# A change to a kernel

A Trainium2 kernel in raw Bass. Each change is traced through the code before it is run; then its result is given, and at the end why.

## The inputs

From the reference program:

~~~python
kernel_name = 'mk_xattn_ffn_d2_seqx_r8_27bf2f'
~~~

The reference program's inputs, by name, type and shape:

~~~text
x: float32 [4, 256, 128]
ctx_1024: float32 [4, 256, 128]
L0_xattn_Wq: float32 [128, 128]
L0_xattn_bq: float32 [128]
L0_xattn_Wk: float32 [128, 128]
L0_xattn_bk: float32 [128]
L0_xattn_Wv: float32 [128, 128]
L0_xattn_bv: float32 [128]
L0_xattn_Wo: float32 [128, 128]
L0_xattn_bo: float32 [128]
L0_ffn_gate_w1: float32 [128, 128]
L0_ffn_gate_b1: float32 [128]
L0_ffn_gate_w2: float32 [8, 128]
L0_ffn_gate_b2: float32 [8]
L0_ffn_W1: float32 [512, 128]
L0_ffn_b1: float32 [512]
L0_ffn_W2: float32 [128, 512]
L0_ffn_b2: float32 [128]
L0_ffn_TW1: float32 [8, 512, 128]
L0_ffn_Tb1: float32 [8, 512]
L0_ffn_TW2: float32 [8, 128, 512]
L0_ffn_Tb2: float32 [8, 128]
L1_xattn_wq_w: float32 [128, 1024]
L1_xattn_wq_b: float32 [1024]
L1_xattn_wk_w: float32 [128, 1024]
L1_xattn_wk_b: float32 [1024]
L1_xattn_wv_w: float32 [128, 1024]
L1_xattn_wv_b: float32 [1024]
L1_xattn_mk: float32 [1, 128, 1024]
L1_xattn_mv: float32 [1, 128, 1024]
L1_xattn_wo_w: float32 [1024, 128]
L1_xattn_wo_b: float32 [128]
L1_ffn_Wr: float32 [128, 8]
L1_ffn_router_bias: float32 [8]
L1_ffn_Wg: float32 [4, 128, 64]
L1_ffn_Wu: float32 [4, 128, 64]
L1_ffn_Wd: float32 [4, 64, 128]
L1_ffn_conv_w: float32 [4, 1, 128]
L1_ffn_conv_b: float32 [128]
~~~

## The kernel

This version passes the check below. Parts that the changes do not touch are left out, as marked.

~~~python
from contextlib import ExitStack
import numpy as np
import concourse.bass as bass
from concourse import mybir
F32 = mybir.dt.float32
BF16 = mybir.dt.bfloat16
ALU = mybir.AluOpType
ACT = mybir.ActivationFunctionType
AX = mybir.AxisListType
P = 128
B, S, D = 4, 256, 128
T = B * S
NT = T // P
TB = S // P
H = 16
DK0 = D // H
DK1 = 64
MEM = 128
KT1 = (S + MEM) // P
E, F = 8, 512
J = P // E
FC = F // P
EM, EI = 4, 64
KC = 4
EPS = 1e-5
BF16_ONES = float(np.array(0x3F803F80, np.uint32).view(np.float32))
CUBIC = 0.044715
SETS = 4
ROWS0 = P // SETS
PACK = {}
def _pack(name, *widths):
    at = 0
    for key, w in widths:
        PACK[key] = (name, at, w)
        at += w
    return at
N_EARLY = _pack("early", ("wk0", D), ("wv0", D), ("wq0", D), ("ident", P), ("bk0", 1), ("bq0", 1),
                ("gb1", 1), ("gb2", 1), ("b1", FC), ("bq1", H // 2), ("bk1", H // 2), ("convw", KC))
N_LATE = _pack("late", ("wo0", D), ("pick", 2 * 32), ("gw1", D), ("gw2", P),
               ("delta", J), ("w1", F), ("w2", FC * D), ("tb1", F), ("tb2", D), ("wgu", 2 * EM * EI),
               ("wd", 2 * D), ("wr", E), ("before", E * E))
ROWS = {}
_at = 0
for _k, _w in (("bv0", D), ("bo0", D), ("b2", D), ("bo1", D), ("convb", D), ("rb", E), ("bv1", H * DK1)):
# ... lines 45 to 50 stand in the diff
    def small(kind, key, readers, banks):
        units.append((kind, key, (banks[ring[0] % len(banks)],), readers))
        ring[0] += 1
    def double(kind, key, readers, banks):
        ring[0] += ring[0] % 2
        at = ring[0] % len(banks)
        units.append((kind, key, banks[at:at + 2], readers))
        ring[0] += 2
    def two(kind, key, readers, banks):
        at = ring[0] % len(banks)
        units.append((kind, key, (banks[at], banks[(at + 1) % len(banks)]), readers))
        ring[0] += 2
    def step(kind, key, engines="v"):
        units.append((kind, key, (), engines))
    def place(todo, banks):
        for kind, key, readers in todo:
            if readers in ("", "A"):
                step(kind, key, "a" if readers else "v")
            elif kind == "a1":
                double(kind, key, readers, banks)
            else:
                small(kind, key, readers, banks)
    everything, wide, narrow0, narrow1 = tuple(range(8)), (0, 1, 2, 3, 4, 5), (4, 5, 6, 7), (0, 1, 7)
# ... lines 74 to 91 left out
    def scores(b, g):
        for u in (2 * g, 2 * g + 1):
            at = 2 * (u % 2)
# ... lines 95 to 118 left out
        for key in due[:-1]:
            two("a0", key, "v", narrow0)
        scores(b, g)
        for key in due[-1:]:
# ... lines 123 to 188 left out
    pairs = H // 2
    for c in range(pairs):
        for qt in range(TB):
            double("a1", (0, c, qt), "v", wide)
        place(beside[c], wide)
        if c + 2 < pairs:
            small("q1", (0, c + 2), "a", wide)
    step("parts1", (0,))
    for c in range(3):
        small("q1", (1, c), "a", wide)
    small("t1", (0,), "v", wide)
# ... lines 200 to 224 stand in the diff
        spare = narrow1 if b == B - 1 else narrow1[2:]
        if nb < B:
            double("a1", (nb, nc_, 0), "v", narrow1[:2])
        units.append(("s1", (b, hp), (2, 3, 4, 5), "a"))
        if nb < B:
            double("a1", (nb, nc_, 1), "v", narrow1[:2])
        if hp == pairs - 1 and b + 1 < B:
            step("parts1", (b + 1,))
        if n:
            after(n - 1)
# ... lines 235 to 255 stand in the diff
        place([(kind, (B - 1,), readers)] if kind == "pass" else
              [(kind, (t,), readers) for t in range(NT - TB, NT)], everything)
    return units
def xattn_ffn_kernel(nc, x, ctx_t, early, late, rows, tw1, tw2, wq1, wk1, wv1, wo1, mem_k, mem_v, out):
    units = schedule()
    index, count, read_count, when_read = {}, {}, {}, {}
    last_of_bank, before = {}, []
    for kind, key, banks, readers in units:
        count[kind] = count.get(kind, 0) + 1
        index[kind, key] = (count[kind], banks)
        before.append([last_of_bank.get(k) for k in banks])
        reads = len(banks) if kind == "a0" else 1
        for who in readers or "v":
            read_count[kind, who] = read_count.get((kind, who), 0) + reads
# ... lines 270 to 273 left out
    with ExitStack() as ctx:
        def sb(name, shape, dt=F32):
            return ctx.enter_context(nc.sbuf_tensor(name, shape, dt))
        sems = {}
        def sem(name):
            if name not in sems:
                sems[name] = ctx.enter_context(nc.semaphore(name))
            return sems[name]
        psum = ctx.enter_context(nc.psum_tensor("psum", [P, 8, 512], F32))
        scores1 = psum[:, 2:6, :].rearrange("p (j b) n -> p j (b n)", j=2)[:, :, 0:KT1 * S]
        r_q = sb("r_q", [P, 2 * H * S])
# ... lines 285 to 287 left out
        r_w = sb("r_w", [P, 6144])
        r_v = sb("r_v", [P, NT * H * DK1])
        tw_sb = [r_q[:, i * 4096:(i + 1) * 4096] for i in (1, 0)]
        pairs, keys = H // 2, S + MEM
# ... lines 292 to 300 left out
        wq1_sb, wk1_sb, wv1_sb, wo1_sb = (r_w[:, i * 1024:(i + 1) * 1024] for i in range(4))
        pick_max = r_w[:, 4096:4096 + pairs * P // 2].bitcast(BF16).rearrange("p (c m) -> p c m", c=pairs)
# ... lines 303 to 305 left out
        ct1 = [r_o[:, i * 2048:(i + 1) * 2048].rearrange("p (c s) -> p c s", c=H // 2) for i in range(2)]
        ff_u = [r_o[:, b * 1024:(b + 1) * 1024] for b in range(B)]
        ff_y = [r_q[:, 4096 + b * 1024:4096 + (b + 1) * 1024] for b in range(B)]
        sums1 = r_k[:, 6144:8192]
        out_and_sums = r_ko[:, 6144:12288].rearrange("p (n c s) -> p n c s", n=3, s=S)
        inverse1 = r_q[:, 4096:6144].rearrange("p (c s) -> p c s", s=S)
# ... lines 312 to 318 stand in the diff
            "p (t i j) -> p t i j", t=TB, i=E) for i in range(2))
        ctx_sb = sb("ctx_sb", [P, T])
        early_sb = sb("early_sb", [P, N_EARLY])
        late_sb = sb("late_sb", [P, N_LATE])
        rows_sb = sb("rows_sb", [P, N_ROWS])
        def pk(key, p=P):
            name, at, w = PACK[key]
            return (early_sb if name == "early" else late_sb)[0:p, at:at + w]
        xs = [sb("x0_sb", [P, NT, D]), sb("x1_sb", [P, NT, D]), sb("x2_sb", [P, NT, D])]
        xs.append(xs[0])
        xb = xs
        xn = sb("xn", [P, NT, D])
        xt = sb("xt", [P, T])
        stats = sb("stats", [P, NT, 6])
# ... lines 333 to 337 left out
        nm0 = sb("nm0", [P, 3, TB, P])
        bias0 = sb("bias0", [P, SETS, 2])
        ident_bf = sb("ident_bf", [P, P], BF16)
        nm_part1 = sb("nm_part1", [P, TB, 2, DK1], BF16)
        nmt1 = sb("nmt1", [P, 2, S], BF16)
        pick_sum = sb("pick_sum", [P, 2, pairs])
        rden1 = sb("rden1", [P, 2, S])
        rden0 = rden1[:, 0, :]
        ones64 = sb("ones64", [P, DK1])
        hsum = sb("hsum", [P, B])
        gate_relu = rden1[:, 1, :]
        gcol = sb("gcol", [P, B])
        gwide = sb("gwide", [P, B, P])
        gdiag = sb("gdiag", [P, B, J])
# ... lines 352 to 358 stand in the diff
        inverse_rows = nc.dram_tensor("inverse_rows", [2, 2048], F32).ap()
        def row(key):
# ... lines 361 to 369 stand in the diff
            n, banks = index[kind, key]
            eng.wait_ge(sem(kind + "_filled"), n)
            return banks[0]
        def bank(n, cols=slice(0, 512), parts_=slice(0, P)):
            return psum[parts_, n, cols]
# ... lines 375 to 378 left out
        def _(sp):
            sp.dma_start(xs[0][:, 0:TB, :], x_tiles[:, 0:TB, :]).then_inc(sem("x_first_loaded"), 16)
            sp.dma_start(early_sb[:, :], early).then_inc(sem("early_loaded"), 16)
            sp.dma_start(ctx_sb[:, 0:S], ctx_t[:, 0:S]).then_inc(sem("ctx_first_loaded"), 16)
            sp.wait_ge(sem("bias0_cleared"), 1)
            at = PACK["bk0"][1]
            biases = early[:, at:at + 2].rearrange("(g j d) n -> j d g n", j=SETS, d=DK0)
            at = PACK["ident"][1]
            for j in range(SETS):
                rows_ = ROWS0 * j
                sp.dma_start(bias0[rows_:rows_ + DK0, :, :], biases[j]).then_inc(sem("bias0_loaded"), 16)
                sp.dma_start(bias0[rows_ + DK0:rows_ + DK0 + SETS, :, :].rearrange("p g n -> p (g n)"),
                             early[0:2 * SETS:2, at:at + 2 * SETS]).then_inc(sem("bias0_loaded"), 16)
            sp.dma_start(xs[0][:, TB:NT, :], x_tiles[:, TB:NT, :]).then_inc(sem("x_loaded"), 16)
            sp.dma_start(ctx_sb[:, S:T], ctx_t[:, S:T]).then_inc(sem("ctx_loaded"), 16)
            sp.dma_start(rows_sb[:, :], rows.broadcast_to([P, N_ROWS])).then_inc(sem("rows_loaded"), 16)
            sp.dma_start(late_sb[:, :], late).then_inc(sem("late_loaded"), 16)
            sp.dma_start(wv1_sb, wv1).then_inc(sem("wv1_loaded"), 16)
            half = tw_sb[0].shape[1] // 2
            for i, w in enumerate((tw1, tw2)):
                for j in range(2):
                    sp.dma_start(tw_sb[i][:, j * half:(j + 1) * half], w[:, j * half:(j + 1) * half]).then_inc(
                        sem("tw_loaded"), 16)
                if i == 0:
                    sp.dma_start(wk1_sb, wk1).then_inc(sem("wk1_loaded"), 16)
            sp.dma_start(wq1_sb, wq1).then_inc(sem("wq1_loaded"), 16)
            sp.dma_start(wo1_sb, wo1).then_inc(sem("wo1_loaded"), 16)
            for i in range(2):
                sp.wait_ge(sem("s0_filled"), (B - 1 + i) * 8)
                for j in range(2):
                    sp.dma_start(kb[i][j * DK1:(j + 1) * DK1, :, S:keys], mem_k[:, j::2, :]).then_inc(
# ... lines 410 to 430 stand in the diff
                sp.dma_start(out_tiles[:, t, :], xs[1][:, t, :]).then_inc(sem("out_stored"), 16)
            sp.wait_ge(sem("out_stored"), 16 * NT)
        @block.tensor
        def _(pe):
            def matmul(o, w, m, start=True, stop=True):
                return nc.tensor.matmul(o, w, m, start=start, stop=stop, skip_group_check=True)
# ... lines 437 to 446 left out
            def v0_(o, half):
                for t in range(4):
                    at = half * 512 + t * P
                    mm = matmul(bank(o, slice(t * P, (t + 1) * P)), ctx_sb[:, at:at + P], pk("wv0"))
                return mm
            def transposes(layer, o, b):
                pe.wait_ge(sem("xn_ready"), layer * B + b + 1)
# ... lines 454 to 465 left out
            def row_group(u, j):
                at = ROWS0 * (2 * (u % 2) + j)
                return u // 2, slice(at, at + ROWS0)
            def a0(o, b, u):
                for kind in ("q0", "k0"):
                    who = "v" if kind == "q0" and b == 0 else "a"
                    pe.wait_ge(sem(f"{kind}_read_{who}"), when_read[kind, (b, u // 4), who])
# ... lines 473 to 534 left out
            def merge(i, o, k):
# ... lines 536 to 538 left out
                for n in range(8):
                    at = (k * 8 + n) * P if i == 0 else (n * FC + k) * P
# ... lines 541 to 576 left out
            def a1(o, b, c, qt):
                for kind in ("qk",) if b >= 2 else ("q1", "k1"):
                    pe.wait_ge(sem(f"{kind}_read_a"), when_read[kind, (b, c), "a"])
# ... lines 580 to 592 left out
            def s1(o, b, c):
# ... lines 594 to 597 left out
                for j in range(2):
                    matmul(bank(o + 2 * j).rearrange("p (k s) -> p k s", k=2), pick_max[rows_[j], c, :],
                           nmt1[rows_[j], b % 2, :].unsqueeze(1).to_broadcast([DK1, 2, S]), stop=False)
# ... lines 601 to 606 left out
                                    qa[b % 2][rows_[j], c, :], start=False)
                return mm
            def o1(o, b, hp):
                pe.wait_ge(sem("s1_read_a"), pairs * b + hp + 1)
# ... lines 611 to 617 stand in the diff
                        w = v1[:, b * TB + kt] if kt < TB else mem_v_sb
                        matmul(bank(o, out_at, slice(j * DK1, (j + 1) * DK1)), w[:, h * DK1:(h + 1) * DK1],
                               p1[:, (H * b + h) % 4, kt, :], start=(kt == 0), stop=(kt == KT1 - 1))
                pe.wait_ge(sem("key_sum_ready"), pairs * b + hp + 1)
                for j in range(2):
                    mm = matmul(bank(o, sum_at, slice(j * DK1, (j + 1) * DK1)), ones64[:, :],
                                key_sum[:, hp % 2, j, :])
                return mm
# ... lines 626 to 648 stand in the diff
                    mm = nc.tensor.transpose(bank(o, slice(c * P, (c + 1) * P)), hid[t % 2][:, c * P:(c + 1) * P],
                                             ident)
                return mm
# ... lines 652 to 660 stand in the diff
                                pk("wd")[:, c * D:(c + 1) * D], start=False, stop=(c == 1))
                return mm
            emit = {
                "k0": k0, "v0": v0_, "q0": q0, "a0": a0, "t0": t0, "s0": s0, "o0": o0, "d0": d0, "w0": w0,
                "v1": v1_, "k1": k1, "g1": g1, "gc": gc, "mb": mb, "u1": u1, "y1": y1, "q1": q1, "qk": qk, "a1": a1, "t1": t1,
                "s1": s1, "o1": o1, "w1": w1, "rt": rt, "gu": gu, "ht": ht, "f3": f3,
# ... lines 667 to 670 left out
            for (kind, key, banks, _), earlier in zip(units, before):
# ... lines 672 to 678 left out
        def _(act):
            def done(ins, kind):
                return ins.then_inc(sem(kind + "_read_a"), 1)
            act.wait_ge(sem("early_loaded"), 16)
            act.wait_ge(sem("pads_cleared"), 1)
            def spread(to, of):
                nc.scalar.activation(to.rearrange("p g (j r) -> p g j r", j=SETS)[:, :, :, 0:DK0],
                                     of.rearrange("p (g j d) -> p g j d", g=SETS, j=SETS), ACT.Copy).then_inc(
# ... lines 687 to 689 left out
            for kind, key, banks, readers in units:
# ... lines 691 to 693 left out
                if kind in ("k0", "q0"):
                    b, i = key
                    to, bias = (k0_sb, bias0[:, :, 0]) if kind == "k0" else (q0_sb, bias0[:, :, 1])
                    if b == 0:
                        act.wait_ge(sem("bias0_loaded"), 2 * SETS * 16)
                    for j in range(2):
                        g = 2 * i + j
                        ins = nc.scalar.activation(to[:, b, g, :], bank(o, slice(j * S, (j + 1) * S)), ACT.Identity,
                                                   bias=bias[:, g:g + 1])
                    done(ins, kind)
                elif kind in ("xt0", "xt1", "xt2", "xt3"):
                    layer, b = int(kind[2]), key[0]
                    if layer == 1:
                        act.wait_ge(sem("q0_filled"), 2 * (b + 1))
                    if layer == 2:
                        act.wait_ge(sem("u1_filled"), 2 * (b + 1))
# ... lines 710 to 716 stand in the diff
                    if n >= 4:
                        act.wait_ge(sem("o0_filled"), (n - 4) // 2 + 1)
                    nc.scalar.activation(p0[:, n % 4].rearrange("p j k s -> p j (k s)"), psum[:, o:o + 2, :], ACT.Exp,
                                         scale=float(DK0) ** -0.5).then_inc(sem("s0_read_a"), 1)
                elif kind == "o0":
# ... lines 722 to 724 left out
                    nc.scalar.activation(u0[b % 2][:, g * S:(g + 1) * S], bank(o, slice(0, S)),
                                         ACT.Copy).then_inc(sem("o0_read_a"), 1)
# ... lines 727 to 732 left out
                elif kind in ("k1", "q1"):
# ... lines 734 to 738 left out
                    to = (kb if kind == "k1" else qa)[b % 2]
                    bias = pk("bk1" if kind == "k1" else "bq1")
                    done(nc.scalar.activation(to[:, c, 0:S], bank(o, slice(0, S)), ACT.Identity,
                                              bias=bias[:, c:c + 1]), kind)
                elif kind == "qk":
                    b, c = key
                    act.wait_ge(sem("s1_filled"), index["s1", (b - 2, c)][0])
                    nc.scalar.activation(qa[b % 2][:, c, :], bank(o, slice(0, S)), ACT.Identity,
                                         bias=pk("bq1")[:, c:c + 1])
                    done(nc.scalar.activation(kb[b % 2][:, c, 0:S], bank(o, slice(S, 2 * S)), ACT.Identity,
                                              bias=pk("bk1")[:, c:c + 1]), kind)
                elif kind == "u1":
# ... lines 751 to 755 left out
                    for j in range(2):
                        c = 2 * c2 + j
                        of = bank(o, slice(j * S, (j + 1) * S))
                        nc.scalar.activation(ff_u[b][:, c * S:(c + 1) * S], of, ACT.Identity, bias=mb1[:, c, b:b + 1])
                        ins = nc.scalar.activation(ff_y[b][:, c * S:(c + 1) * S], of, ACT.Square,
                                                   bias=mb1_root[:, c, b:b + 1], scale=CUBIC ** 0.5)
                    ins.then_inc(sem("u1_read_a"), 1)
                elif kind == "tanh":
                    b = key[0]
                    act.wait_ge(sem("cubic_ready"), b + 1)
                    nc.scalar.activation(ff_y[b], ff_y[b], ACT.Tanh,
                                         scale=0.7978845608028654).then_inc(sem("tanh_ready"), 1)
                elif kind == "s1":
                    b, c = key
                    n = pairs * b + c
                    if n >= 2:
                        act.wait_ge(sem("o1_filled"), n - 1)
                    elif n == 0:
                        act.wait_ge(sem("y1_filled"), B)
                    at = 2 * (n % 2)
                    nc.scalar.activation(p1[:, at:at + 2].rearrange("p n k s -> p n (k s)"), scores1, ACT.Exp,
                                         scale=float(DK1) ** -0.5).then_inc(sem("s1_read_a"), 1)
                elif kind == "o1":
                    b, c = key
                    if b == 0 and c == 0:
                        act.wait_ge(sem("y1_filled"), B)
                    if b and c == 0:
                        act.wait_ge(sem("sums1_gathered"), 2 * 16 * b)
                    if b >= 2 and c == 0:
                        act.wait_ge(sem("w1_filled"), b - 1)
                    done(nc.scalar.activation(out_and_sums[:, 0:2 + b % 2:1 + b % 2, c, :],
# ... lines 787 to 794 stand in the diff
                        act.wait_ge(sem("gu_read_v"), t - 1)
                    nc.scalar.activation(gu_t[t % 2], bank(o, slice(0, 256)), ACT.Tanh,
                                         scale=0.5).then_inc(sem("gu_read_a"), 1)
                elif kind == "ht":
# ... lines 799 to 801 left out
                    nc.scalar.activation(hidt[t % 2], bank(o, slice(0, 256)), ACT.Copy).then_inc(sem("ht_read_a"), 1)
        @block.gpsimd
        def _(pool):
            steps = [0]
            def then(ins):
                steps[0] += 1
                ins.then_inc(sem("pool_step"), 1)
                pool.wait_ge(sem("pool_step"), steps[0])
# ... lines 810 to 813 left out
            def inverse_root(layer, b):
                if layer * B + b:
                    pool.wait_ge(sem("rstd_ready"), layer * B + b)
                t = slice(b * TB, (b + 1) * TB)
                pool.wait_ge(sem("mv_ready"), layer * B + b + 1)
# ... lines 819 to 830 left out
            pool.wait_ge(sem("early_loaded"), 16)
            spots = ident.rearrange("p (j r n c) -> p j r n c", j=2, n=2, c=pairs)[:, :, 0]
            for j in range(2):
                then(nc.gpsimd.tensor_tensor(pick_sum[:, j, :], spots[:, j, 0, :], spots[:, j, 1, :], ALU.add))
# ... lines 835 to 843 stand in the diff
                ins.then_inc(sem("bias_added"), 1)
            for b in range(B):
                pool.wait_ge(sem("xn_ready"), b + 1)
                add_bias(0, b, "bo0")
            for b in range(B):
                inverse_root(1, b)
                pool.wait_ge(sem("xn_ready"), B + b + 1)
                add_bias(1, b, "b2")
            for b in range(B):
# ... lines 853 to 864 stand in the diff
                add_bias(3, b, "convb")
                pool.wait_ge(sem("bias_added"), 3 * B + b + 1)
            pool.wait_ge(sem("y1_filled"), B)
            for b in range(B):
                for hp in range(H // 2):
                    pair = pairs * b + hp
                    pool.wait_ge(sem("s1_read_a"), pair + 1)
                    if pair >= 2:
                        pool.wait_ge(sem("o1_filled"), pair - 1)
                    n = 2 * (pair % 2)
# ... lines 875 to 896 stand in the diff
            def then(ins):
                steps[0] += 1
                ins.then_inc(sem("vector_step"), 1)
                dve.wait_ge(sem("vector_step"), steps[0])
            def signal(ins, kind):
                return ins.then_inc(sem(kind + "_read_v"), 1)
            def moments(layer, b):
                src = xs[layer]
                for t in range(b * TB, (b + 1) * TB):
                    ins = nc.vector.bn_stats(stats[:, t, :], src[:, t, :])
                then(ins)
                for t in range(b * TB, (b + 1) * TB):
                    ins = nc.vector.bn_aggr(mv[:, t, :], stats[:, t, :])
                ins.then_inc(sem("mv_ready"), 1)
            def normalise(layer, b):
                dve.wait_ge(sem("rstd_ready"), layer * B + b + 1)
                if layer:
                    dve.wait_ge(sem(f"xt{layer - 1}_filled"), b + 1)
                for t in range(b * TB, (b + 1) * TB):
                    ins = nc.vector.tensor_scalar(xn[:, t, :], xs[layer][:, t, :], mv[:, t, 0:1], rstd[:, t:t + 1],
                                                  ALU.subtract, ALU.mult)
                ins.then_inc(sem("xn_ready"), 1)
            def cubic(b):
                dve.wait_ge(sem("u1_read_a"), 2 * b + 2)
                nc.vector.scalar_tensor_tensor(ff_y[b], ff_y[b], 1.0, ff_u[b], ALU.add, ALU.mult).then_inc(
                    sem("cubic_ready"), 1)
            def gate(b):
                dve.wait_ge(sem("tanh_ready"), b + 1)
                nc.vector.scalar_tensor_tensor(ff_y[b], ff_y[b], 1.0, ff_u[b], ALU.add, ALU.mult).then_inc(
# ... lines 926 to 935 stand in the diff
                then(nc.vector.tensor_tensor(cmp_eq, other, mine, ALU.is_equal))
                then(nc.vector.tensor_tensor(cmp_eq.rearrange("p t i j -> p t (i j)"),
                                             cmp_eq.rearrange("p t i j -> p t (i j)"),
                                             pk("before").unsqueeze(1).to_broadcast([P, TB, E * E]), ALU.mult))
                then(nc.vector.tensor_tensor(cmp_gt.rearrange("p t i j -> p (t i j)"),
# ... lines 941 to 955 stand in the diff
                of, to = xt[:, b * S:(b + 1) * S], conv[:, b * S:(b + 1) * S]
                then(nc.vector.tensor_scalar(to, of, pk("convw")[:, KC - 1:KC], None, ALU.mult))
                for k in range(KC - 1):
                    back = KC - 1 - k
                    ins = nc.vector.scalar_tensor_tensor(to[:, back:], of[:, 0:S - back], pk("convw")[:, k:k + 1],
                                                         to[:, back:], ALU.mult, ALU.add)
                    if k < KC - 2:
                        then(ins)
                ins.then_inc(sem("conv_ready"), 1)
            def pass_through(b):
# ... lines 966 to 971 stand in the diff
                for t in range(b * TB, (b + 1) * TB):
                    ins = nc.vector.tensor_scalar(xn[:, t, :], xn[:, t, :], 0.0, router[:, 3, t, EM + 3:EM + 4],
                                                  ALU.max, ALU.mult)
                then(ins)
                nc.vector.tensor_tensor(xs[2][:, both, :], xs[2][:, both, :], xn[:, both, :], ALU.add).then_inc(
                    sem("pass_ready"), 1)
            for kind, key, banks, readers in units:
# ... lines 979 to 981 left out
                if kind == "moments":
                    layer, b = key
                    if layer:
# ... lines 985 to 1000 left out
                elif kind == "v0":
# ... lines 1002 to 1004 left out
                    for t in range(4):
                        ins = nc.vector.tensor_tensor(
# ... lines 1007 to 1009 left out
                    ins.then_inc(sem("v0_read_v"), 1)
# ... lines 1011 to 1016 left out
                elif kind == "a0":
                    b, u = key
                    g, at = u // 2, ROWS0 * 2 * (u % 2) + DK0 + u // 2
# ... lines 1020 to 1029 left out
                elif kind == "t0":
# ... lines 1031 to 1036 left out
                    if b == 0 and part == 0:
                        nc.vector.tensor_copy(ident_bf[:, :], ident).then_inc(sem("ident_ready"), 1)
# ... lines 1039 to 1046 left out
                elif kind in ("w0", "w1"):
                    b, layer = key[0], 0 if kind == "w0" else 2
                    dve.wait_ge(sem("bias_added"), layer * B + b + 1)
# ... lines 1050 to 1055 left out
                elif kind == "v1":
                    t, half = key
                    cols = slice(half * 512, (half + 1) * 512)
# ... lines 1059 to 1061 left out
                elif kind == "gc":
# ... lines 1063 to 1065 left out
                    for b in range(B):
                        ins = nc.vector.tensor_scalar(gdiag[:, b, :], pk("delta"), gcol[:, b:b + 1], None, ALU.mult)
                    ins.then_inc(sem("gdiag_ready"), 1)
                    for b in range(B):
                        ins = nc.vector.tensor_scalar(gwide[:, b, :], ident, 0.0, gcol[:, b:b + 1], ALU.mult, ALU.add)
                    then(ins)
                    ins = nc.vector.tensor_scalar(gwide[:, :, :].rearrange("p b n -> p (b n)"),
# ... lines 1073 to 1109 left out
                elif kind == "parts1":
                    b = key[0]
                    high, low = (nm_part1[:, :, :, n * pairs:(n + 1) * pairs] for n in range(2))
                    dve.wait_ge(sem("a1_read_v"), TB * pairs * (b + 1))
# ... lines 1114 to 1117 left out
                    then(nc.vector.tensor_copy(high, neg_max1[:, b % 2]))
                    nc.vector.tensor_tensor(low, neg_max1[:, b % 2], high, ALU.subtract).then_inc(
                        sem("nm_part1_ready"), 1)
                elif kind == "t1":
                    b = key[0]
                    if b >= 2:
                        dve.wait_ge(sem("s1_filled"), index["s1", (b - 2, pairs - 1)][0])
                    signal(nc.vector.tensor_copy(nmt1[:, b % 2, :], bank(o, slice(0, P)).bitcast(BF16)), kind)
# ... lines 1126 to 1132 stand in the diff
                    signal(nc.vector.tensor_tensor(ct1[b % 2][:, hp, :], bank(o, slice(0, S)), rd, ALU.mult), "o1")
                elif kind == "inverse1":
                    b = key[0]
                    dve.wait_ge(sem("sums1_gathered"), 2 * 16 * (b + 1))
# ... lines 1137 to 1142 stand in the diff
                    dve.wait_ge(sem("gu_read_a"), t + 1)
                    then(nc.vector.scalar_tensor_tensor(w, gt, 1.0, bank(o, slice(0, 256)), ALU.add, ALU.mult))
                    if t >= 2:
                        dve.wait_ge(sem("hid_ready"), t - 1)
                    signal(nc.vector.tensor_tensor(w, w, bank(o, slice(256, 512)), ALU.mult), kind)
                elif kind == "weigh":
                    t = key[0]
                    dve.wait_ge(sem("route_ready"), t // TB + 1)
                    dve.wait_ge(sem("gu_read_v"), t + 1)
# ... lines 1152 to 1160 stand in the diff
                    dve.wait_ge(sem("pass_ready"), t // TB + 1)
                    y = xs[1][:, t, :]
                    signal(nc.vector.tensor_tensor(y, bank(o, slice(0, D)), xs[2][:, t, :], ALU.add), kind)
def _layout(inp):
    g = {k: np.ascontiguousarray(np.asarray(v)) for k, v in inp.items()}
    def cols(v, n=P):
        return np.ascontiguousarray(v.reshape(-1, n).T)
    f_order = np.arange(F).reshape(J, F // J).T.reshape(-1)
    pack = {}
    pack["wk0"], pack["wv0"], pack["wq0"] = (g[f"L0_xattn_W{c}"].T for c in "kvq")
    pack["ident"] = np.eye(P, dtype=np.float32)
    pack["bk0"], pack["bq0"] = cols(g["L0_xattn_bk"]), cols(g["L0_xattn_bq"])
    pack["gb1"] = cols(g["L0_ffn_gate_b1"])
# ... lines 1174 to 1189 left out
    tb1, tb2 = np.zeros((P, F), np.float32), np.zeros((P, D), np.float32)
# ... lines 1191 to 1196 left out
    pack["before"] = np.tile(np.tril(np.ones((E, E), np.float32), -1).reshape(1, -1), (P, 1))
# ... lines 1198 to 1215 left out
def kernel(**inputs):
# ... lines 1217 to 1220 left out
    for name, a in _layout(inputs).items():
        a = np.ascontiguousarray(a)
        arrays[f"in_{name}"] = a
        args.append(nc.dram_tensor(f"in_{name}", a.shape, F32, kind="ExternalInput").ap())
    args.append(nc.dram_tensor("out_x", (T, D), F32, kind="ExternalOutput").ap())
# ... lines 1226 to 1228 left out
~~~

## The check

Each version is built for the chip and then run in the instruction-level simulator with its race detector on. The run must end, and the outputs must be finite and agree with the reference within bounds. A version can fail by a data race, a semaphore race, a deadlock, NaN or inf, wrong values, a read of memory that it has not written, or a refusal by the build. The simulator fills memory that was never written with NaN and refuses most reads of bytes that still belong to an earlier tile.

## Change 1, to the kernel above

~~~diff
--- before.py
+++ after.py
@@ -45,6 +45,8 @@
     ROWS[_k] = (_at, _w)
     _at += _w
 N_ROWS = _at
+def in_group(b, c):
+    return c < (H // 4 if b == B - 1 else H // 2 - 2)
 def schedule():
     units = []
     ring = [0]
@@ -200,25 +202,23 @@
     for qt in range(TB):
         double("a1", (1, 0, qt), "v", wide)
     def last_layer(b):
+        rest = [("weigh", (2 * b,), ""), ("weigh", (2 * b + 1,), ""), ("ht", (2 * b,), "a"), ("ht", (2 * b + 1,), "a"),
+                ("pass", (b,), "")]
         return [[("xt3", (b,), "a")],
-                [("rt", (b,), "a"), ("conv", (b,), ""), ("gu", (2 * b,), "av")],
+                [("rt", (b,), "a"), ("gu", (2 * b,), "av"), ("conv", (b,), "")],
                 [("route", (b,), ""), ("gu", (2 * b + 1,), "av")],
-                [("weigh", (2 * b,), ""), ("weigh", (2 * b + 1,), "")],
-                [("ht", (2 * b,), "a"), ("ht", (2 * b + 1,), "a"), ("pass", (b,), "")],
-                [("f3", (2 * b,), "v")], [("f3", (2 * b + 1,), "v")]]
-    last_layer_from = (0, 3, 8)
-    finishing = [[] for _ in range(3 * pairs)]
-    for i, first in enumerate(last_layer_from):
-        for n, todo in enumerate(last_layer(i)):
-            finishing[first + n] += todo
-    finishing[pairs + 3] = sum(finishing[pairs + 3:], [])
+                rest[:3], rest[3:] + [("f3", (2 * b,), "v")], [("f3", (2 * b + 1,), "v")]]
+    finishing = {}
+    for b in range(B - 1):
+        for i, todo in enumerate(last_layer(b)):
+            finishing[pairs * (b + 1) + 4 + i] = todo
     def after(n):
         b, c = divmod(n, pairs)
-        if b == B - 1:
+        if in_group(b, c):
+            units.append(("o1", (b, c), (6,), "a"))
+        else:
             units.append(("o1", (b, c), (6,), ""))
             step("head_out", (b, c))
-        else:
-            units.append(("o1", (b, c), (6,), "a"))
     for n in range(B * pairs):
         b, hp = divmod(n, pairs)
         nb, nc_ = divmod(n + pairs + 1, pairs)
@@ -235,21 +235,26 @@
         fb, fc = divmod(n + pairs + 3, pairs)
         if fb < B:
             small("qk" if fb > 1 else "q1", (fb, fc), "a", spare)
-        if b == B - 1:
-            place(finishing[hp], narrow1)
         if hp == pairs - 1 and b + 1 < B:
             small("t1", (b + 1,), "v", spare)
+        place(finishing.get(n, []), spare)
+        if hp == 7 and b < B - 1:
+            step("inverse1", (b,))
+        if hp == 6 and b == B - 1:
+            step("inverse1", (b,))
         if hp == 1 and b:
-            step("inverse1", (b - 1,))
-        if hp == 6 and b:
+            for i in range(3):
+                step("scale", (b - 1, i))
+        if hp == 2 and b:
             small("w1", (b - 1,), "v", spare)
-        if hp == 7 and b:
+        if hp == 3 and b:
             step("norm", (3, b - 1))
-    for todo in finishing[pairs:pairs + 3]:
-        place(todo, narrow1)
+    for i in range(2):
+        step("scale", (B - 1, i))
     after(B * pairs - 1)
-    place(finishing[pairs + 3], narrow1)
     small("w1", (B - 1,), "v", narrow1)
+    for n in range(B * pairs, B * pairs + 2):
+        place(finishing[n], narrow1)
     step("norm", (3, B - 1))
     place([("xt3", (B - 1,), "a"), ("rt", (B - 1,), "a"), ("route", (B - 1,), "")], everything)
     for kind, readers in (("gu", "av"), ("weigh", ""), ("ht", "a"), ("pass", ""), ("f3", "v")):
@@ -312,7 +317,6 @@
         mem_v_sb = r_p[:, 4 * KT1 * S:4 * KT1 * S + H * DK1]
         v0 = r_v[:, 0:NT * H * 32].rearrange("p (t h e) -> p t h e", t=NT, h=H)
         v1 = r_v[:, :].rearrange("p (t n) -> p t n", t=NT)
-        hid, hidt, gu_t, gu_w = ([r_q[:, n * 512 + i * 256:n * 512 + (i + 1) * 256] for i in range(2)] for n in range(4))
         conv = r_q[:, 6144:6144 + T]
         router = r_q[:, 7168:7168 + 4 * NT * E].rearrange("p (n t e) -> p n t e", n=4, t=NT)
         cmp_gt, cmp_eq = (r_q[:, 7424 + i * TB * E * E:7424 + (i + 1) * TB * E * E].rearrange(
@@ -352,7 +356,13 @@
         mb1 = sb("mb1", [P, FC, B])
         mb1_root = sb("mb1_root", [P, FC, B])
         key_sum = late_sb[:, PACK["w1"][1]:PACK["w1"][1] + 4 * S].rearrange("p (n j s) -> p n j s", n=2, j=2)
+        spare_w = [r_w[:, 4608 + i * 256:4864 + i * 256] for i in range(6)]
+        hid, hidt, gu_t = spare_w[0:2], spare_w[2:4], spare_w[4:6]
+        gu_w = [late_sb[:, PACK["tb1"][1] + i * 256:PACK["tb1"][1] + (i + 1) * 256] for i in range(2)]
         rank = sb("rank", [P, NT, E])
+        half_bias = sb("half_bias", [P, E])
+        xt_last = r_v[:, 0:S + 4]
+        taps = [r_v[:, 512 + k * P:512 + (k + 1) * P] for k in range(KC)]
         cw_sum = sb("cw_sum", [P, 2, NT])
         stay = sb("stay", [P, NT])
         sums_c, inverse_c = sb("sums_c", [P, 32]), sb("inverse_c", [P, 32])
@@ -361,9 +371,9 @@
             at, w = ROWS[key]
             return rows_sb[:, at:at + w]
         ident = pk("ident")
-        def o1_columns(b):
+        def o1_columns(b, c):
             first, second = slice(0, S), slice(S, 2 * S)
-            return (first, second) if b == B - 1 else (second, first)
+            return (second, first) if in_group(b, c) else (first, second)
         def nm_buffer(b, part):
             return 2 if (b, part) == (0, 1) else b % 2
         def ready(eng, kind, *key):
@@ -410,21 +420,25 @@
                         sem("mem_k_loaded"), 16)
             sp.wait_ge(sem("y1_filled"), B)
             sp.dma_start(mem_v_sb, mem_v).then_inc(sem("memv_loaded"), 16)
-            for b in range(B - 1):
-                sp.wait_ge(sem("o1_read_a"), pairs * (b + 1))
+            for b in range(B):
+                if b == 0:
+                    sp.wait_ge(sem("sums_c_cleared"), 1)
+                group = sum(in_group(b, c) for c in range(pairs))
+                sp.wait_ge(sem("o1_read_a"), when_read["o1", (b, group - 1), "a"])
+                blocks, cols = group * S // 32, slice(0, group * S)
                 for j in range(2):
-                    sp.dma_start(sums_c[j * DK1:(j + 1) * DK1, :],
-                                 sums1[j * DK1:j * DK1 + 1, :].rearrange("p (n x) -> p n x", x=32)).then_inc(
+                    sp.dma_start(sums_c[j * DK1:j * DK1 + blocks, :],
+                                 sums1[j * DK1:j * DK1 + 1, cols].rearrange("p (n x) -> p n x", x=32)).then_inc(
                                      sem("sums1_gathered"), 16)
                 sp.wait_ge(sem("inverse1_ready"), b + 1)
                 sp.dma_start(inverse_rows.rearrange("j (n x) -> (j n) x", x=32), inverse_c[:, :]).then_inc(
                     sem("inverse1_written"), 16)
                 sp.wait_ge(sem("inverse1_written"), 16 * (b + 1))
                 if b:
-                    sp.wait_ge(sem("ct1_scaled"), 4 * b)
+                    sp.wait_ge(sem("ct1_scaled"), 3 * b)
                 for j in range(2):
-                    sp.dma_start(r_q[j * DK1:(j + 1) * DK1, 4096:6144],
-                                 inverse_rows[j:j + 1, :].broadcast_to([DK1, 2048])).then_inc(
+                    sp.dma_start(r_q[j * DK1:(j + 1) * DK1, 4096:4096 + group * S],
+                                 inverse_rows[j:j + 1, cols].broadcast_to([DK1, group * S])).then_inc(
                                      sem("inverse1_loaded"), 16)
             for t in range(NT):
                 sp.wait_ge(sem("f3_read_v"), t + 1)
@@ -611,7 +625,7 @@
                 if b == 0 and hp == 0:
                     pe.wait_ge(sem("memv_loaded"), 16)
                     pe.wait_ge(sem("ones64_ready"), 1)
-                out_at, sum_at = o1_columns(b)
+                out_at, sum_at = o1_columns(b, hp)
                 for kt in range(KT1):
                     for j in range(2):
                         h = 2 * hp + j
@@ -626,23 +640,27 @@
             def w1(o, b):
                 pe.wait_ge(sem("wo1_loaded"), 16)
                 for c in range(H // 2):
-                    if b == B - 1:
-                        pe.wait_ge(sem("o1_read_v"), c + 1)
+                    if in_group(b, c):
+                        pe.wait_ge(sem("ct1_scaled"), 3 * b + c // 2 + 1)
                     else:
-                        pe.wait_ge(sem("ct1_scaled"), 4 * b + c // 2 + 1)
+                        pe.wait_ge(sem("o1_read_v"), when_read["o1", (b, c), "v"])
                     for t in range(TB):
                         mm = matmul(bank(o, slice(t * P, (t + 1) * P)), ct1[b % 2][:, c, t * P:(t + 1) * P],
                                     wo1_sb[:, c * D:(c + 1) * D], start=(c == 0 and t == 0),
                                     stop=(c == H // 2 - 1))
                 return mm
+            def xt3_tile(t):
+                if t < NT - TB:
+                    return xt[:, t * P:(t + 1) * P]
+                at = KC + (t - NT + TB) * P
+                return xt_last[:, at:at + P]
             def rt(o, b):
                 pe.wait_ge(sem("xt3_read_a"), b + 1)
                 for t in range(TB):
-                    at = (b * TB + t) * P
-                    mm = matmul(bank(o, slice(t * E, (t + 1) * E)), xt[:, at:at + P], pk("wr"))
+                    mm = matmul(bank(o, slice(t * E, (t + 1) * E)), xt3_tile(b * TB + t), pk("wr"))
                 return mm
             def gu(o, t):
-                return matmul(bank(o), xt[:, t * P:(t + 1) * P], pk("wgu"))
+                return matmul(bank(o), xt3_tile(t), pk("wgu"))
             def ht(o, t):
                 pe.wait_ge(sem("hid_ready"), t + 1)
                 for c in range(2):
@@ -652,9 +670,12 @@
             def f3(o, t):
                 if t < NT - TB:
                     pe.wait_ge(sem("conv_ready"), t // TB + 1)
+                    matmul(bank(o, slice(0, D)), conv[:, t * P:(t + 1) * P], ident, stop=False)
                 else:
-                    pe.wait_ge(sem("last_conv_ready"), 1)
-                matmul(bank(o, slice(0, D)), conv[:, t * P:(t + 1) * P], ident, stop=False)
+                    pe.wait_ge(sem("taps_ready"), 1)
+                    for k in range(KC):
+                        at = k + 1 + (t - NT + TB) * P
+                        matmul(bank(o, slice(0, D)), xt_last[:, at:at + P], taps[k], start=(k == 0), stop=False)
                 pe.wait_ge(sem("ht_read_a"), t + 1)
                 for c in range(2):
                     mm = matmul(bank(o, slice(0, D)), hidt[t % 2][:, c * P:(c + 1) * P],
@@ -710,7 +731,11 @@
                     if layer == 3:
                         kind2 = "qk" if b >= 2 else "q1"
                         act.wait_ge(sem(kind2 + "_filled"), index[kind2, (b, H // 2 - 1)][0])
-                    done(nc.scalar.activation(xt[:, b * S:(b + 1) * S], bank(o, slice(0, S)), ACT.Copy), kind)
+                    to = xt[:, b * S:(b + 1) * S]
+                    if layer == 3 and b == B - 1:
+                        act.wait_ge(sem("taps_ready"), 1)
+                        to = xt_last[:, KC:KC + S]
+                    done(nc.scalar.activation(to, bank(o, slice(0, S)), ACT.Copy), kind)
                 elif kind == "s0":
                     b, u = key
                     n = 8 * b + u
@@ -787,8 +812,13 @@
                                               bank(o).rearrange("p (n s) -> p n s", n=2), ACT.Copy), kind)
                 elif kind == "rt":
                     b = key[0]
-                    nc.scalar.activation(router[:, 0, b * TB:(b + 1) * TB].rearrange("p t e -> p (t e)"),
-                                         bank(o, slice(0, TB * E)), ACT.Tanh, scale=0.5).then_inc(sem("rt_read_a"), 1)
+                    tiles = slice(b * TB, (b + 1) * TB)
+                    nc.scalar.activation(router[:, 0, tiles].rearrange("p t e -> p (t e)"), bank(o, slice(0, TB * E)),
+                                         ACT.Tanh, scale=0.5).then_inc(sem("rt_read_a"), 1)
+                    act.wait_ge(sem("rt_read_a"), b + 1)
+                    act.wait_ge(sem("half_bias_ready"), 1)
+                    nc.scalar.activation(router[:, 2, tiles], router[:, 0, tiles], ACT.Copy, bias=0.5,
+                                         scale=0.5).then_inc(sem("sigmoid_ready"), 1)
                 elif kind == "gu":
                     t = key[0]
                     if t >= 2:
@@ -835,9 +865,11 @@
             then(nc.gpsimd.tensor_tensor(pick_sum[:, 0, :], pick_sum[:, 0, :], pick_sum[:, 1, :], ALU.add))
             nc.gpsimd.tensor_copy(pick_max, pick_sum[:, 0, :].unsqueeze(2).to_broadcast([P, pairs, P])).then_inc(
                 sem("pick_max_ready"), 1)
+            nc.gpsimd.memset(sums_c[:, :], 1.0).then_inc(sem("sums_c_cleared"), 1)
             nc.gpsimd.memset(nm_part1[:, :, :, :].rearrange("p t j n -> p (t j n)"), 0.0).then_inc(
                 sem("nm_part1_cleared"), 1)
             pool.wait_ge(sem("rows_loaded"), 16)
+            nc.gpsimd.tensor_scalar(half_bias[:, :], row("rb"), 0.5, None, ALU.add).then_inc(sem("half_bias_ready"), 1)
             def add_bias(layer, b, key):
                 for t in range(b * TB, (b + 1) * TB):
                     ins = nc.gpsimd.tensor_tensor(xb[layer][:, t, :], xs[layer][:, t, :], row(key), ALU.add)
@@ -853,12 +885,12 @@
                 inverse_root(2, b)
                 pool.wait_ge(sem("xn_ready"), 2 * B + b + 1)
                 add_bias(2, b, "bo1")
-            def scale(b, i):
-                pool.wait_ge(sem("inverse1_loaded"), 2 * 16 * (b + 1))
-                pool.wait_ge(sem("o1_read_a"), pairs * (b + 1))
-                cs = slice(2 * i, 2 * i + 2)
-                nc.gpsimd.tensor_tensor(ct1[b % 2][:, cs, :], ct1[b % 2][:, cs, :], inverse1[:, cs, :],
-                                        ALU.mult).then_inc(sem("ct1_scaled"), 1)
+            def prepare_taps():
+                pool.wait_ge(sem("o1_filled"), pairs * (B - 2) + 1)
+                pool.wait_ge(sem("early_loaded"), 16)
+                for k in range(KC):
+                    then(nc.gpsimd.tensor_scalar(taps[k], ident, pk("convw")[:, k:k + 1], None, ALU.mult))
+                nc.gpsimd.memset(xt_last[:, 0:KC], 0.0).then_inc(sem("taps_ready"), 1)
             def finish_layer(b):
                 inverse_root(3, b)
                 pool.wait_ge(sem("xn_ready"), 3 * B + b + 1)
@@ -875,22 +907,11 @@
                     to = key_sum[:, pair % 2]
                     then(nc.gpsimd.tensor_tensor(to, p1[:, n:n + 2, 0, :], p1[:, n:n + 2, 1, :], ALU.add))
                     nc.gpsimd.tensor_tensor(to, to, p1[:, n:n + 2, 2, :], ALU.add).then_inc(sem("key_sum_ready"), 1)
-                    if b and hp in (4, 5):
-                        for i in (2 * hp - 8, 2 * hp - 7):
-                            scale(b - 1, i)
-                    if b and hp == 6:
+                    if b and hp == 2:
                         finish_layer(b - 1)
+                    if b == B - 1 and hp == 5:
+                        prepare_taps()
             finish_layer(B - 1)
-            pool.wait_ge(sem("xt3_read_a"), B)
-            of, to, term = xt[:, T - S:T], conv[:, T - S:T], key_sum[:, 0, 0, :]
-            then(nc.gpsimd.tensor_scalar(to, of, pk("convw")[:, KC - 1:KC], None, ALU.mult))
-            for k in range(KC - 1):
-                back = KC - 1 - k
-                then(nc.gpsimd.tensor_scalar(term, of, pk("convw")[:, k:k + 1], None, ALU.mult))
-                ins = nc.gpsimd.tensor_tensor(to[:, back:], to[:, back:], term[:, 0:S - back], ALU.add)
-                if k < KC - 2:
-                    then(ins)
-            ins.then_inc(sem("last_conv_ready"), 1)
         @block.vector
         def _(dve):
             steps = [0]
@@ -926,10 +947,11 @@
                     sem("ffy_ready"), 1)
             def routing(b):
                 tiles = slice(b * TB, (b + 1) * TB)
-                s, biased, chosen, cw = (router[:, i, tiles] for i in range(4))
+                tanh, biased, s, cw = (router[:, i, tiles] for i in range(4))
                 dve.wait_ge(sem("rt_read_a"), b + 1)
-                then(nc.vector.tensor_scalar(s, s, 0.5, 0.5, ALU.mult, ALU.add))
-                then(nc.vector.tensor_tensor(biased, s, row("rb").unsqueeze(1).to_broadcast([P, TB, E]), ALU.add))
+                dve.wait_ge(sem("half_bias_ready"), 1)
+                then(nc.vector.scalar_tensor_tensor(biased, tanh, 0.5, half_bias[:, :].unsqueeze(1).to_broadcast(
+                    [P, TB, E]), ALU.mult, ALU.add))
                 other = biased.unsqueeze(2).to_broadcast([P, TB, E, E])
                 mine = biased.unsqueeze(3).to_broadcast([P, TB, E, E])
                 nc.vector.tensor_tensor(cmp_gt, other, mine, ALU.is_gt)
@@ -941,15 +963,13 @@
                                              cmp_gt.rearrange("p t i j -> p (t i j)"),
                                              cmp_eq.rearrange("p t i j -> p (t i j)"), ALU.add))
                 then(nc.vector.tensor_reduce(rank[:, tiles], cmp_gt, AX.X, ALU.add))
-                then(nc.vector.tensor_scalar(chosen, rank[:, tiles], 1.5, None, ALU.is_lt))
-                then(nc.vector.tensor_tensor(cw, s, chosen, ALU.mult))
+                dve.wait_ge(sem("sigmoid_ready"), b + 1)
+                then(nc.vector.scalar_tensor_tensor(cw, rank[:, tiles], 1.5, s, ALU.is_lt, ALU.mult))
                 total, inverse = cw_sum[:, 0, tiles], cw_sum[:, 1, tiles]
                 then(nc.vector.tensor_reduce(total, cw, AX.X, ALU.add))
                 then(nc.vector.tensor_scalar(total, total, 1e-9, None, ALU.add))
                 then(nc.vector.reciprocal(inverse, total))
-                then(nc.vector.tensor_tensor(cw, cw, inverse.unsqueeze(2).to_broadcast([P, TB, E]), ALU.mult))
-                nc.vector.tensor_tensor(stay[:, tiles], cw[:, :, EM], cw[:, :, EM + 2], ALU.add)
-                nc.vector.tensor_scalar(cw[:, :, 0:EM], cw[:, :, 0:EM], 0.5, None, ALU.mult).then_inc(
+                nc.vector.tensor_tensor(cw, cw, inverse.unsqueeze(2).to_broadcast([P, TB, E]), ALU.mult).then_inc(
                     sem("route_ready"), 1)
             def convolve(b):
                 dve.wait_ge(sem("xt3_read_a"), b + 1)
@@ -966,6 +986,8 @@
                 dve.wait_ge(sem("route_ready"), b + 1)
                 dve.wait_ge(sem("bias_added"), 3 * B + b + 1)
                 both = slice(b * TB, (b + 1) * TB)
+                then(nc.vector.tensor_tensor(stay[:, both], router[:, 3, both, EM], router[:, 3, both, EM + 2],
+                                             ALU.add))
                 for t in range(b * TB, (b + 1) * TB):
                     nc.vector.scalar_tensor_tensor(xs[2][:, t, :], xn[:, t, :], stay[:, t:t + 1], xs[3][:, t, :],
                                                    ALU.mult, ALU.add)
@@ -1126,7 +1148,9 @@
                 elif kind == "head_out":
                     b, hp = key
                     o = ready(dve, "o1", b, hp)
-                    if hp == 0:
+                    if b == 0:
+                        dve.wait_ge(sem("y1_filled"), B)
+                    if b >= 2:
                         dve.wait_ge(sem("w1_filled"), b - 1)
                     rd = rden1[:, hp % 2, :]
                     then(nc.vector.reciprocal(rd, bank(o, slice(S, 2 * S))))
@@ -1137,6 +1161,13 @@
                     if b:
                         dve.wait_ge(sem("inverse1_written"), 16 * b)
                     nc.vector.reciprocal(inverse_c[:, :], sums_c[:, :]).then_inc(sem("inverse1_ready"), 1)
+                elif kind == "scale":
+                    b, i = key
+                    dve.wait_ge(sem("inverse1_loaded"), 2 * 16 * (b + 1))
+                    dve.wait_ge(sem("o1_read_a"), when_read["o1", (b, 2 * i + 1), "a"])
+                    cs = slice(2 * i, 2 * i + 2)
+                    nc.vector.tensor_tensor(ct1[b % 2][:, cs, :], ct1[b % 2][:, cs, :], inverse1[:, cs, :],
+                                            ALU.mult).then_inc(sem("ct1_scaled"), 1)
                 elif kind == "gu":
                     t = key[0]
                     gt, w = gu_t[t % 2], gu_w[t % 2]
@@ -1152,9 +1183,9 @@
                     if t >= 2:
                         dve.wait_ge(sem("ht_filled"), t - 1)
                     w = gu_w[t % 2]
-                    nc.vector.tensor_tensor(
-                        hid[t % 2].rearrange("p (e i) -> p e i", e=EM), w.rearrange("p (e i) -> p e i", e=EM),
-                        router[:, 3, t, 0:EM].unsqueeze(2).to_broadcast([P, EM, EI]), ALU.mult).then_inc(
+                    nc.vector.scalar_tensor_tensor(
+                        hid[t % 2].rearrange("p (e i) -> p e i", e=EM), w.rearrange("p (e i) -> p e i", e=EM), 0.5,
+                        router[:, 3, t, 0:EM].unsqueeze(2).to_broadcast([P, EM, EI]), ALU.mult, ALU.mult).then_inc(
                             sem("hid_ready"), 1)
                 elif kind == "f3":
                     t = key[0]
~~~

### Trace

1. Hunks in order.
   - `in_group(b, c)`: c<6 for b<3, c<4 for b=3. It picks which o1 outputs (bank 6) go to ScalarE and which to VectorE `head_out`.
   - Schedule: `finishing` keyed by n. New places for inverse1, scale, w1 and norm.
   - `hid`, `hidt`, `gu_t` move to `r_w[4608:6144]`, `gu_w` to `tb1` in `late_sb`. New `half_bias`, `xt_last`, `taps` (the last two in `r_v`).
   - `o1_columns(b, c)`.
   - SP: gather of `group*S` sums, inverse store, inverse load.
   - PE: w1 waits, `xt3_tile`, f3 by taps.
   - ScalarE: last xt3 goes to `xt_last`; rt also writes router plane 2.
   - Pool: `sums_c` memset, `half_bias`, `prepare_taps`; scale and the last conv removed.
   - VectorE: routing, `stay` in pass, head_out waits, scale, weigh.

2. Does the schedule drop a unit? `last_layer(b)` has 6 entries. Keys are 12..17, 20..25 and 28..33. The loop covers n=0..31, and `range(B * pairs, B * pairs + 2)` places 32 and 33. For b=2: 28 xt3; 29 rt, gu(4), conv; 30 route, gu(5); 31 weigh(4), weigh(5), ht(4); 32 ht(5), pass, f3(4); 33 f3(5). Every kind appears, and conv is absent only for b=3, where f3 no longer reads `conv`.

3. Do o1 halves agree? In the group, `(second, first)` puts sums in columns 0:256 and output in 256:512. ScalarE copies plane 0 to `out_and_sums[0]` (sums) and plane 1 to index 1 or 2. Outside, `head_out` takes the reciprocal of `S:2S` and multiplies `0:S`; the order is `(first, second)`. They agree for (0,5), (0,6), (3,3) and (3,4).

4. Gather: blocks = 6*256/32 = 48 for b<3, 32 for b=3. Destination rows are 0:48 and 64:112, later 0:32 and 64:96. Does `reciprocal(inverse_c[:, :], sums_c[:, :])` read unwritten rows 48:64? Pool's memset to 1.0 fills all 128. SP waits `sums_c_cleared` before its first gather DMA, and VectorE waits 32 on `sums1_gathered`, so that write is before the read. At b=3 rows 32:48 hold old finite sums and their inverses are not loaded.

5. Rewrites of the shared buffers. Gather b+1 follows SP's wait on `inverse1_ready` b+1. Storing `inverse_rows` for b follows inverse1(b), which follows scale(b-1) on VectorE; that scale waited `inverse1_loaded` 32*b, so the old load is done. Loading for b waits `ct1_scaled` 3*b: 3, 6, 9. Scale steps number 3+3+3+2 = 11. The last w1 asks for at most 9+3//2+1 = 11. Exact.

6. Reuse of `ct1`: act o1(b,0) and every head_out for b>=2 wait `w1_filled` b-1. Batch 2 gets w1(0), batch 3 gets w1(1), the former readers of the same half. For b=0, `head_out` waits `y1_filled` 4, so `ff_u` under the columns is released; batch 1 follows on VectorE. w1's c=6,7 wait `when_read["o1", (b, c), "v"]`; `readers or "v"` counts those units under v, and each head_out signals once. The definition of `when_read` is in left-out lines, though its use follows the same form elsewhere.

7. Could Pool's earlier `finish_layer(b-1)` at hp==2 stall the ring? Take b=1. Pool has signalled key sums through pair 10, then needs moments after w1(0) at n=10. PE before that w1 has issued o1(9), needing key_sum 10, counted. w1(0) needs scale(0) at n=9 and head_out(0,7) at n=8. Then `xn_ready` comes from norm at n=11; PE before it issues o1(10), whose key sum exists. act s1 for pair 11 waits `o1_filled` 10, that is o1(9). Key_sum of pair 11 is first needed at n=12. No cycle. At b=3 the same offsets hold.

8. inverse1(b) at hp==7 waits for SP, which waits ScalarE's read of (b,5); o1(b,5) was emitted at hp==6. For b=3, inverse1 at n=30 needs (3,3), emitted at n=28. SP's preceding load needs `ct1_scaled` 9, but only after `inverse1_ready` 3; scale(2) sits at n=25, after inverse1(2) at n=23. SP's load for b=2 needs just 6. Progress continues.

9. `taps` use `r_v` 512:1024 and `xt_last` 0:260, both inside v1 tile 0 (0:1024). Only batch 0 reads tile 0. `prepare_taps` waits `o1_filled` 17, past batch 0's 8. ScalarE waits `taps_ready` before writing 4:260; the memset covers 0:4. Each tap goes through `then`, and the final memset follows those waits, so one signal covers all.

10. Tap indices: shift is 3-k, so position s reads column 4+s-(3-k) = s+k+1, as written. Tile 7, k=3: 4+128 = 132 to 260, in bounds. k=0, s=0 reads column 1, zero. `taps[k]` is ident times a per-partition weight, so the product is x·diag(w). k=0 starts, the rest and the wd matmuls accumulate. PE saw `xt3_read_a` 4 in rt.

11. Routing: tanh t gives biased = 0.5t+(rb+0.5), the old value. `sigmoid_ready` is awaited before `s` is read. ScalarE waits its own `rt_read_a` before re-reading plane 0; the Trainium skill warns that an engine's own read-after-write needs a semaphore. `is_lt` then `mult` fuses chosen*s. The removed halving reappears as 0.5 in weigh; pass reads column EM+3, which was never halved. `stay` is computed in pass under `then`, after `route_ready`.

12. New homes. `pick_max` occupies `r_w` 4096:4608; the six buffers fill 4608:6144. `key_sum` covers w1 and w2 (1024 columns), `gu_w` the 512 of tb1. `late_sb` was loaded long before, and merges precede y1. Whether another name in left-out lines 292-305 holds `r_w` 4608:6144 cannot be settled. Reuse: gu_t waits `gu_read_v`, hid waits `ht_filled`; hidt's wait is left out and untouched.

13. Bank 7 between batches: place, w1 and q units share it in PE order. In step 31, ht(4) waits `hid_ready` from weigh(4), itself after gu and route in VectorE order. The transposes of xn finish before pass rewrites xn, through `xt3_read_a`, rt and `route_ready`. SBUF growth is only `half_bias`, a few tens of bytes.

14. Weighing: no count is off and no cycle was found. The riskiest new accesses are `xt_last` and `taps` over v1, closed by `pool.wait_ge(sem("o1_filled"), pairs * (B - 2) + 1)`, and the inverse buffers, closed by `ct1_scaled` 3*b. The residue is the unseen use of `r_w` above 4608. The forecast is a pass.

Verdict before the run: it passes the check (chance of passing: 79 in 100).

### Result

The version passed the check.

## Why change 1 passed

A near version read memory that it had not written, or went out of bounds:

~~~text
RuntimeError: Attempt to read data for sbuf tensor sums_c (id: 44) accessed memory that's partially uninitialized
~~~

From that version to this one:

~~~diff
--- before.py
+++ after.py
@@ -422,4 +422,6 @@
             sp.dma_start(mem_v_sb, mem_v).then_inc(sem("memv_loaded"), 16)
             for b in range(B):
+                if b == 0:
+                    sp.wait_ge(sem("sums_c_cleared"), 1)
                 group = sum(in_group(b, c) for c in range(pairs))
                 sp.wait_ge(sem("o1_read_a"), when_read["o1", (b, group - 1), "a"])
@@ -864,4 +866,5 @@
             nc.gpsimd.tensor_copy(pick_max, pick_sum[:, 0, :].unsqueeze(2).to_broadcast([P, pairs, P])).then_inc(
                 sem("pick_max_ready"), 1)
+            nc.gpsimd.memset(sums_c[:, :], 1.0).then_inc(sem("sums_c_cleared"), 1)
             nc.gpsimd.memset(nm_part1[:, :, :, :].rearrange("p t j n -> p (t j n)"), 0.0).then_inc(
                 sem("nm_part1_cleared"), 1)
~~~

The easiest place to break is `sums_c`. The change gathers only the grouped pairs: `blocks` is 6*256/32 = 48 for batches 0 to 2 and 4*256/32 = 32 for batch 3. The two DMAs of batch 0 therefore fill rows 0:48 and 64:112. `nc.vector.reciprocal(inverse_c[:, :], sums_c[:, :])` still reads all 128 rows, so rows 48:64 and 112:128 need another writer.

That writer is `nc.gpsimd.memset(sums_c[:, :], 1.0)`. It is ordered before the read by a chain: SP waits for `sums_c_cleared` before its first gather, and VectorE waits for 32 on `sums1_gathered` before the first reciprocal. For batch 3, rows 32:48 and 96:112 hold old finite sums, whose inverses are stored but not loaded, since the load takes only `cols`.

The near version lacks both the memset and the wait, and its message names `sums_c` as "partially uninitialized". The reading instruction is likely that first reciprocal, the full-tensor read in the printed code; the message does not name it. The deciding rule is the check's: no read of memory the version has not written. A version with the memset but without SP's wait was not run; without that wait no semaphore of the memset's own would order the Pool write before the DMA write. What would remain includes Pool's program order up to its later `key_sum_ready` signals, then the chain through PE's o1 and `o1_read_a` to SP; whether the race detector accepts that is not shown.

On a chip. No chip run of this version is shown, and a pass in the simulator leaves that open.

The trace in hindsight. The forecast was right. Step 4 decided it: it asked who writes the rows that the partial gather skips and closed that with the memset and SP's wait. It named rows 48:64; rows 112:128 are skipped too and are covered by the same memset.

Step 8 is false in "SP's preceding load needs `ct1_scaled` 9, but only after `inverse1_ready` 3". The load that needs 9 is batch 3's, after `inverse1_ready` 4; the preceding load, batch 2's, needs 6, as the step's sentence "SP's load for b=2 needs just 6" says. The progress finding stands.

Steps 6 and 12 rested partly on left-out lines: the definition of `when_read` and other names over `r_w` from 4608. The pass leaves no failure from either in the simulator.

To carry over. When a DMA into a buffer is narrowed to part of its rows, check whether a later full-tensor read still covers the skipped rows, and find both the write that fills them and the waits that put it before that read.
